# A change to a kernel

A Trainium2 kernel in raw Bass. Each change is traced through the code before it is run; then its result is given, and at the end why.

## The inputs

From the reference program:

~~~python
kernel_name = 'mk_decoder_preln_d2_seqx_r4_464df0'
~~~

The reference program's inputs, by name, type and shape:

~~~text
x: float32 [2, 512, 256]
ctx_1024: float32 [2, 1024, 256]
L0_attn_scale1: float32 [256]
L0_attn_scale2: float32 [256]
L0_attn_gamma: float32 [256]
L0_attn_qkv_w: float32 [768, 256]
L0_attn_proj_w: float32 [256, 256]
L0_attn_proj_b: float32 [256]
L0_attn_conv1_w: float32 [512, 256]
L0_attn_conv1_b: float32 [512]
L0_attn_conv2_w: float32 [256, 512]
L0_attn_conv2_b: float32 [256]
L0_xattn_Wq: float32 [256, 256]
L0_xattn_Wk: float32 [256, 256]
L0_ffn_w_gate: float32 [1024, 256]
L0_ffn_w_up: float32 [1024, 256]
L0_ffn_w_down: float32 [256, 1024]
L1_attn_q_w: float32 [256, 256]
L1_attn_q_b: float32 [256]
L1_attn_k_w: float32 [256, 256]
L1_attn_k_b: float32 [256]
L1_attn_v_w: float32 [256, 256]
L1_attn_v_b: float32 [256]
L1_attn_o_w: float32 [256, 256]
L1_attn_o_b: float32 [256]
L1_xattn_Wq: float32 [256, 256]
L1_xattn_bq: float32 [256]
L1_xattn_Wk: float32 [256, 256]
L1_xattn_bk: float32 [256]
L1_xattn_Wv: float32 [256, 256]
L1_xattn_bv: float32 [256]
L1_xattn_Wo: float32 [256, 256]
L1_xattn_bo: float32 [256]
L1_ffn_base_W: float32 [256, 256]
L1_ffn_base_b: float32 [256]
L1_ffn_disc_mu: float32 [8, 256]
L1_ffn_disc_sigma: float32 [8, 256]
L1_ffn_down_W: float32 [8, 256, 64]
L1_ffn_down_b: float32 [8, 64]
L1_ffn_up_W: float32 [8, 64, 256]
L1_ffn_up_b: float32 [8, 256]
L1_ffn_conv_W: float32 [8, 256, 256]
L1_ffn_conv_b: float32 [8, 256]
~~~

## The kernel

This version passes the check below. Parts that the changes do not touch are left out, as marked.

~~~python
from contextlib import ExitStack
import numpy as np
import concourse.bass as bass
from concourse import mybir
P = 128
B, S, D = 2, 512, 256
SC = 1024
H, DH = 16, 16
T = B * S // P
TB = S // P
CT = B * SC // P
CTB = SC // P
C = D // P
HC = P // DH
HID = 512
MC = HID // P
INNER = 1024
KC = INNER // P
E, R = 8, 64
K_TOP = 64
NTOP = K_TOP // 8
NBLK = 16
BLK = SC // NBLK
PAIRS = B * H * TB // 2
V1 = DH + 1
I32 = mybir.dt.int32
KV = P + HC
AUG = DH + 2
F32 = mybir.dt.float32
BF16 = mybir.dt.bfloat16
U32 = mybir.dt.uint32
ALU = mybir.AluOpType
ACT = mybir.ActivationFunctionType
AX = mybir.AxisListType
LN_EPS = 1e-5
RMS_GAIN = 16.0 + 1e-6
ROUND = 12582912.0
MARK = -3.0e38
MASKED = -1.0e30
def decoder(nc, t):
    with ExitStack() as ctx:
        def sb(name, shape, dt=F32):
            return ctx.enter_context(nc.sbuf_tensor(name, shape, dt))
        sems = {}
        def sem(name):
            if name not in sems:
                sems[name] = ctx.enter_context(nc.semaphore(name))
            return sems[name]
        bank = [ctx.enter_context(nc.psum_tensor(f"bank{i}", [P, 512], F32)) for i in range(2)]
        wide = [ctx.enter_context(nc.psum_tensor(f"wide{i}", [P, 1024], F32)) for i in range(3)]
        def half(i, j):
            return wide[i][:, 512 * j:512 * j + 512]
# ... lines 53 to 79 left out
        rows = {n: sb("r_" + n, [1, k]) for n, k in
                {"proj_b": D, "conv2_b": D, "av_b": D, "ao_b": D, "lkv_b": 2 * D, "lo_b": D,
                 "base_b": D}.items()}
        gamma = sb("gamma", [P, D])
        vB = sb("vB", [P, B * H * CTB * V1])
        w_mean = sb("w_mean", [P, 3])
        w_scale = sb("w_scale", [P, 3])
        w_abs = sb("w_abs", [P, 3])
        gate_out = sb("gate_out", [P, TB])
        bq_dram = nc.dram_tensor("bq_dram", [B * H * DH, S], F32, kind="Internal").ap()
        bk_dram = nc.dram_tensor("bk_dram", [B * H * DH, SC], F32, kind="Internal").ap()
        dq_dram = nc.dram_tensor("dq_dram", [B * H * DH, S], F32, kind="Internal").ap()
        dk_dram = nc.dram_tensor("dk_dram", [B * H * DH, S], F32, kind="Internal").ap()
        WORK = 18560
        work = sb("work", [P, WORK])
        class Area:
            def __init__(self):
                self.at = 0
            def take(self, *shape, dt=F32):
                n = int(np.prod(shape))
                words = n if dt != BF16 else (n + 1) // 2
                ap = work[:, self.at:self.at + words]
                self.at += words
                assert self.at <= WORK, self.at
                if dt != F32:
                    ap = ap.bitcast(dt)
                if len(shape) > 1:
                    lab = "abcd"[:len(shape)]
                    ap = ap.rearrange(f"p ({' '.join(lab)}) -> p {' '.join(lab)}",
                                      **{k: v for k, v in zip(lab, shape)})
                return ap
# ... lines 111 to 113 left out
        a_v = a.take(T, C, P + 1)
        a_kv = a.take(B, C, KV)
        a_den = a.take(2, C, HC)
        a_z = a.take(C, HC)
        a_x1 = a.take(T, D)
        a_tmp = a.take(2, D)
        a_hT = a.take(MC, T * P)
        w_raw = [vB[:, 0:C * INNER], vB[:, C * INNER:2 * C * INNER], a.take(C * INNER)]
        b = Area()
        b_q = b.take(2, S)
        b_k = b.take(2, SC)
        b_s = b.take(4, SC)
        b_e = b.take(4, SC)
        b_z = b.take(4, SC)
        b_sgn = b.take(2, SC, dt=BF16)
        b_m = b.take(2, SC, dt=BF16)
        b_proj = b_z[:, 0, :].rearrange("p (a n) -> p a n", a=2)
        b_pT = yT
        b_o = y[:].rearrange("p t d -> p (t d)")
        b_cand = b.take(2, NBLK * 8)
        b_m8 = b.take(2, 8)
        b_f8 = b.take(2, 8)
        b_g8 = b.take(2, 8)
        b_neg = b.take(2)
        b_te = b.take(2)
        b_cnt = b.take(2, 2)
        b_least = b.take(2)
        b_bad = b.take(2)
        b_flagf = b.take(1)
        b_flag = b.take(1, dt=I32)
        b_all = b.take(4, 2)
        b_den = b.take(2)
        b_r = b.take(2)
        g_max = b.take(2, NTOP, 8)
        g_neg = b.take(2, 1)
        g_all = b.take(2, 1)
        g_top = b.take(2, 1)
        g_den = b.take(2, 1)
        g_r = b.take(2, 1)
# ... lines 153 to 211 left out
        f_idx = f.take(8, dt=U32)
        f_down = f.take(B, C, R)
        f_up = f.take(B, D)
        f_conv = f.take(B, C, D)
        f_db = f.take(B)
        f_ub = f.take(B, C)
        f_cb = f.take(B, D)
        f_hT = f.take(T * P)
        f_aT = f.take(C, T * P)
        below = sb("below", [P, 8])
        def wait(eng, name, value):
            if not (isinstance(value, int) and value <= 0):
                eng.wait_ge(sem(name), value)
        def back(i, j, n):
            if n <= j:
                return i, j - n
            if isinstance(i, int) and i == 0:
                return None
            return i - 1, j - n + 4
        block = ctx.enter_context(nc.Block())
        LNS = ["A", "B", "C", "D", "E", "F"]
        @block.sync
        def _(sp):
            sp.dma_start(x[:], t["x"]).then_inc(sem("x_loaded"), 16)
            for n, ap in (("ident", ident), ("blockmask", blockmask), ("headmask", headmask),
                          ("causal", causal), ("below", below)):
                sp.dma_start(ap[:], t[n]).then_inc(sem("const_loaded"), 16)
            for n in ("scale1", "scale2", "conv1_b", "aq_b", "ak_b", "lq_b"):
                sp.dma_start(cols[n][:], t[n]).then_inc(sem("const_loaded"), 16)
            for n in ("proj_b", "conv2_b", "av_b", "ao_b", "lkv_b", "lo_b", "base_b"):
                sp.dma_start(rows[n][:], t[n]).then_inc(sem("const_loaded"), 16)
            sp.dma_start(gamma[:], t["gamma"].broadcast_to([P, D])).then_inc(sem("const_loaded"), 16)
            sp.dma_start(w["qkvT"][:], t["qkvT"]).then_inc(sem("w_A"), 16)
            sp.dma_start(w["projT"][:], t["projT"]).then_inc(sem("w_A"), 16)
            sp.dma_start(w["conv1T"][:], t["conv1T"]).then_inc(sem("w_A"), 16)
            sp.dma_start(conv2T[:], t["conv2T"]).then_inc(sem("w_A"), 16)
            for n, name in enumerate(("gateT", "upT", "downT")):
                sp.dma_start(w_raw[n], t[name]).then_inc(sem("w_raw_loaded"), 16)
            sp.dma_start(ctxT[:], t["ctxT"]).then_inc(sem("w_B"), 16)
            sp.dma_start(w["xkT"][:], t["xkT"]).then_inc(sem("w_B"), 16)
            sp.dma_start(w["xqT"][:], t["xqT"]).then_inc(sem("w_B"), 16)
            for n in ("aqT", "akT", "avT", "aoT", "lqT", "lkvT", "loT", "baseT"):
                sp.dma_start(w[n][:], t[n]).then_inc(sem("w_DEF"), 16)
            sp.wait_ge(sem("w_rounded"), 2)
            sp.dma_start(vB[:], t["ctxV"]).then_inc(sem("w_B"), 16)
            for g in range(C * B):
                cc, bb = g // B, g % B
                sp.wait_ge(sem("b_q_proj"), g + 1)
                sp.dma_start(bq_dram[(bb * C + cc) * P:(bb * C + cc + 1) * P, :],
                             b_proj[:, g % 2, :]).then_inc(sem(f"b_q_stored{g % 2}"), 16)
            for g in range(C * B * 2):
                cc, bb, hh = g // (2 * B), g // 2 % B, g % 2
                sp.wait_ge(sem("b_k_proj"), g + 1)
                sp.dma_start(bk_dram[(bb * C + cc) * P:(bb * C + cc + 1) * P, 512 * hh:512 * hh + 512],
                             b_proj[:, g % 2, :]).then_inc(sem(f"b_k_stored{g % 2}"), 16)
            for g in range(2):
                sp.wait_ge(sem(f"b_q_stored{g}"), 16 * C * B // 2)
                sp.wait_ge(sem(f"b_k_stored{g}"), 16 * C * B)
            def load_b(u, at, name):
                sp.dma_start(b_q[0:DH, u, :], bq_dram[bass.ds(at, DH), :]).then_inc(sem(f"{name}{u}_loaded"), 16)
                sp.dma_start(b_k[0:DH, u, :], bk_dram[bass.ds(at, DH), :]).then_inc(sem(f"{name}{u}_loaded"), 16)
            for name, scored in (("b_head", "b_scores"), ("g_head", "g_scores")):
                def stage_heads():
                    for u in range(2):
                        load_b(u, u * DH, name)
                    with sp.Fori(0, B * H // 2 - 1) as i:
                        for u in range(2):
                            sp.wait_ge(sem(scored), i * (2 * TB) + (u + 1) * TB)
                            load_b(u, (i * 2 + (2 + u)) * DH, name)
                if name == "b_head":
                    stage_heads()
                else:
                    sp.wait_ge(sem("b_flag"), 1)
                    with sp.If(sp.value_load(b_flag[0:1, 0:1], min_val=0, max_val=2 * P) > 0):
                        stage_heads()
            sp.wait_ge(sem("c_added"), T)
            for u in range(2):
                sp.dma_start(d_q[DH:AUG, u, :], t["alibi_q"]).then_inc(sem(f"d_head{u}_loaded"), 16)
            for g in range(C * B):
                cc, bb = g // B, g % B
# ... lines 292 to 296 left out
            sp.wait_ge(sem("d_k_stored"), 16 * C * B)
            def load_d(u, at, ah):
                sp.dma_start(d_q[0:DH, u, :], dq_dram[bass.ds(at, DH), :]).then_inc(sem(f"d_head{u}_loaded"), 16)
                sp.dma_start(d_k[0:DH, u, :], dk_dram[bass.ds(at, DH), :]).then_inc(sem(f"d_head{u}_loaded"), 16)
                sp.dma_start(d_k[DH:AUG, u, :], t["alibi_k"][bass.ds(ah, 2), :]).then_inc(sem(f"d_head{u}_loaded"), 16)
            for u in range(2):
                load_d(u, u * DH, u * 2)
# ... lines 304 to 311 left out
            for bb in range(B):
                k = sp.value_load(f_idx[bb:bb + 1, 0:1], min_val=0, max_val=E - 1)
                sp.dma_start(f_down[:, bb], t["down"][bass.ds(k, 1)].rearrange("a p c r -> p (a c) r")).then_inc(sem("f_expert_loaded"), 16)
                sp.dma_start(f_up[0:R, bb], t["up"][bass.ds(k, 1)].rearrange("a r d -> (a r) d")).then_inc(sem("f_expert_loaded"), 16)
                sp.dma_start(f_conv[:, bb], t["convT"][bass.ds(k, 1)].rearrange("a p c d -> p (a c) d")).then_inc(sem("f_expert_loaded"), 16)
                sp.dma_start(f_db[0:R, bb:bb + 1], t["down_b"][bass.ds(k, 1)].rearrange("a r o -> (a r) o")).then_inc(sem("f_expert_loaded"), 16)
                sp.dma_start(f_ub[:, bb], t["up_b"][bass.ds(k, 1)].rearrange("a p c -> p (a c)")).then_inc(sem("f_expert_loaded"), 16)
                sp.dma_start(f_cb[0:1, bb], t["conv_b"][bass.ds(k, 1)]).then_inc(sem("f_expert_loaded"), 16)
            for tt in range(T):
                sp.wait_ge(sem("f_added"), tt + 1)
# ... lines 322 to 324 left out
        def _(pe):
            def transposes(src, n, dst_banks=bank):
                for tt in range(T):
                    pe.wait_ge(sem("y_ready"), n * T + tt + 1)
                    if tt >= 2:
                        pe.wait_ge(sem("yT_ready"), n * T + tt - 1)
                    for cc in range(C):
                        last = nc.tensor.transpose(dst_banks[tt % 2][:, cc * P:(cc + 1) * P],
                                                   src(tt, cc), ident[:])
                    last.then_inc(sem("y_turned"), 1)
            def tile_of(buf):
                return lambda tt, cc: buf[:, tt, cc * P:(cc + 1) * P]
            def channels_out(dst, wT, col, srcT, tok, n, k=C):
                for ic in range(k):
                    last = nc.tensor.matmul(dst, wT[:, ic, col:col + P], srcT[:, ic, tok:tok + n],
                                            start=(ic == 0), stop=(ic == k - 1))
                return last
            def tokens_out(dst, srcT, tt, wT, lo, n, bias=None, k=C):
                for ic in range(k):
                    last = nc.tensor.matmul(dst, srcT[:, ic, tt * P:(tt + 1) * P], wT[:, ic, lo:lo + n],
                                            start=(ic == 0), stop=(ic == k - 1 and bias is None))
                if bias is not None:
                    last = nc.tensor.matmul(dst, ones[0:1, 0:P], bias, start=False, stop=True)
                return last
# ... lines 349 to 372 left out
            pe.wait_ge(sem("w_abs"), 1)
            nc.tensor.matmul(half(0, 0)[:, 0:3], ones[:], w_abs[:], start=True, stop=True).then_inc(sem("w_abs_ps"), 1)
            for tt in range(T):
                pe.wait_ge(sem("a_kvsum"), tt // TB + 1)
# ... lines 377 to 401 left out
                if tt >= 2:
                    pe.wait_ge(sem("a_added"), tt - 1)
                tokens_out(half(2, tt % 2)[:, 0:D], a_hT, tt, conv2T, 0, D, rows["conv2_b"][:], k=MC).then_inc(sem("a_mlp_ps"), 1)
            transposes(tile_of(y), 3)
            pe.wait_ge(sem("w_B"), 64)
            pe.wait_ge(sem("yT_ready"), 4 * T)
            for g in range(C * B):
                cc, bb = g // B, g % B
                if g >= 2:
                    pe.wait_ge(sem("b_q_proj"), g - 1)
                channels_out(half(0, g % 2), w["xqT"], cc * P, yT, bb * S, S).then_inc(sem("b_q_ps"), 1)
            for g in range(C * B * 2):
                cc, bb, hh = g // (2 * B), g // 2 % B, g % 2
                if g >= 2:
                    pe.wait_ge(sem("b_k_proj"), g - 1)
                channels_out(half(1, g % 2), w["xkT"], cc * P, ctxT, bb * SC + 512 * hh, 512).then_inc(sem("b_k_ps"), 1)
            pe.wait_ge(sem("b_k_proj"), C * B * 2)
            def b_scores(i, j, k):
                u, qt = j // 2 % 2, 2 * (j % 2)
                if qt == 0 and k == 0:
                    pe.wait_ge(sem(f"b_head{u}_loaded"), i * 32 + (32 + 32 * (j // 4)))
                wait(pe, "b_s_copied", i * 8 + (2 * j + k - 1))
                for hh in range(2):
                    last = nc.tensor.matmul(wide[k][:, 512 * hh:512 * hh + 512],
                                            b_q[0:DH, u, (qt + k) * P:(qt + k + 1) * P],
                                            b_k[0:DH, u, 512 * hh:512 * hh + 512], start=True, stop=True)
                last.then_inc(sem("b_scores"), 1)
            def b_turn(i, j, k):
                n = 2 * j + k
                pe.wait_ge(sem("b_weights"), i * 8 + (n + 1))
                for hh in range(2):
                    wait(pe, "b_pT", i * 16 + (2 * n - 1 + hh))
                    for kt in range(CTB // 2 * hh, CTB // 2 * (hh + 1)):
                        last = nc.tensor.transpose(wide[2][:, kt * P:(kt + 1) * P],
                                                   b_z[:, n % 4, kt * P:(kt + 1) * P], ident[:])
                    last.then_inc(sem("b_tr"), 1)
            def b_attend(i, j):
                wait(pe, "b_out", i * 4 + (j - 1))
                for k in range(2):
                    n = 2 * j + k
                    for kt in range(CTB):
                        if kt % (CTB // 2) == 0:
                            pe.wait_ge(sem("b_pT"), i * 16 + (2 * n + kt // (CTB // 2) + 1))
                        last = nc.tensor.matmul(bank[j % 2][:, k * V1:(k + 1) * V1], b_pT[:, k, kt * P:(kt + 1) * P],
                                                vB[:, bass.ds((i * 2 + j // 2) * (CTB * V1) + kt * V1, V1)],
                                                start=(kt == 0), stop=(kt == CTB - 1))
                last.then_inc(sem("b_o_ps"), 1)
            def b_slot(i, j, more=True):
                old = back(i, j, 2)
                for k in range(2):
                    if more:
                        b_scores(i, j + 1, k)
                for k in range(2):
                    if old:
                        b_turn(*old, k)
                if old:
                    b_attend(*old)
# ... lines 459 to 469 left out
            pe.wait_ge(sem("b_bad"), 1)
            pe.wait_ge(sem("b_out"), PAIRS)
            nc.tensor.matmul(bank[0][:, 0:2], ones[:], b_bad, start=True, stop=True).then_inc(sem("b_bad_ps"), 1)
            pe.wait_ge(sem("b_flag"), 1)
            with pe.If(pe.value_load(b_flag[0:1, 0:1], min_val=0, max_val=2 * P) > 0):
                with pe.Fori(0, B * H // 2) as i:
                    def scores(j):
                        u, qt = j // TB, j % TB
                        if qt == 0:
                            pe.wait_ge(sem(f"g_head{u}_loaded"), i * 32 + 32)
                        if j >= 2:
                            pe.wait_ge(sem("g_s_copied"), i * 8 + (j - 1))
                        for hh in range(2):
                            last = nc.tensor.matmul(wide[j % 2][:, 512 * hh:512 * hh + 512],
                                                    b_q[0:DH, u, qt * P:(qt + 1) * P],
                                                    b_k[0:DH, u, 512 * hh:512 * hh + 512], start=True, stop=True)
                        last.then_inc(sem("g_scores"), 1)
                    def weights_out(j):
                        u = j // TB
                        pe.wait_ge(sem("g_probs"), i * 8 + (j + 1))
                        if j >= 1:
                            pe.wait_ge(sem("g_pT"), i * 8 + j)
                        for kt in range(CTB):
                            last = nc.tensor.transpose(wide[2][:, kt * P:(kt + 1) * P],
                                                       b_s[:, 2:4][:, j % 2, kt * P:(kt + 1) * P], ident[:])
                        last.then_inc(sem("g_p_tr"), 1)
                        pe.wait_ge(sem("g_pT"), i * 8 + (j + 1))
                        if j >= 1:
                            pe.wait_ge(sem("g_o"), i * 8 + j)
                        for kt in range(CTB):
                            last = nc.tensor.matmul(bank[0][:, 0:DH], b_pT[:, j % 2, kt * P:(kt + 1) * P],
                                                    vB[:, bass.ds((i * 2 + u) * (CTB * V1) + kt * V1, DH)],
                                                    start=(kt == 0), stop=(kt == CTB - 1))
                        last.then_inc(sem("g_o_ps"), 1)
# ... lines 504 to 558 left out
            def d_scores(i, j):
                u = j % 2
                pe.wait_ge(sem(f"d_head{u}_loaded"), i * 48 + (64 + 48 * (j // 2)))
                for qt in range(TB):
                    n = (qt + 1) * P
                    wait(pe, "d_s", i * 8 + (TB * (j - 1) + qt + 1))
                    nc.tensor.matmul(half(qt // 2, qt % 2)[:, 0:n], d_q[0:AUG, u, qt * P:(qt + 1) * P],
                                     d_k[0:AUG, u, 0:n], start=True, stop=True).then_inc(sem("d_scores"), 1)
            def d_attend(i, j):
                def times_values(qt):
                    pe.wait_ge(sem("d_pT"), i * 8 + (TB * j + qt + 1))
                    for kt in range(qt + 1):
                        last = nc.tensor.matmul(bank[j % 2][:, qt * V1:(qt + 1) * V1], d_pT[:, qt % 2, kt * P:(kt + 1) * P],
                                                d_v[:, bass.ds((i * 2 + j) * (TB * V1) + kt * V1, V1)],
                                                start=(kt == 0), stop=(kt == qt))
                    return last
# ... lines 575 to 586 left out
            def d_slots(i, last=False):
                for j in range(2):
                    if not (last and j == 1):
                        d_scores(i, j + 1)
                    d_attend(i, j)
# ... lines 592 to 687 left out
        def _(act):
            def roots(n):
                act.wait_ge(sem("ln_var"), n)
                nc.scalar.activation(sd[:], var[:], ACT.Sqrt).then_inc(sem("ln_sd"), 1)
            def copy_T(n, scales=None):
                for tt in range(T):
                    act.wait_ge(sem("y_turned"), n * T + tt + 1)
                    if scales is None:
                        nc.scalar.activation(yT[:, :, tt * P:(tt + 1) * P],
                                             bank[tt % 2][:, 0:D].rearrange("p (c n) -> p c n", c=C),
                                             ACT.Copy).then_inc(sem("yT_ready"), 1)
                    else:
                        nc.scalar.activation(yT[:, 0, tt * P:(tt + 1) * P], bank[tt % 2][:, 0:P], ACT.Copy,
                                             scale=cols[scales][:, 0:1])
                        nc.scalar.activation(yT[:, 1, tt * P:(tt + 1) * P], bank[tt % 2][:, P:D], ACT.Copy,
                                             scale=cols[scales][:, 1:2]).then_inc(sem("yT_ready"), 1)
            act.wait_ge(sem("const_loaded"), 16 * 19)
            roots(1)
# ... lines 706 to 714 left out
            for g in range(C * B):
# ... lines 716 to 719 left out
                nc.scalar.activation(a_qT[:, cc, bb * S:(bb + 1) * S], sq[:, g % 2, :], ACT.Exp,
                                     scale=-0.5).then_inc(sem("a_qT"), 1)
            for tt in range(T):
                act.wait_ge(sem("a_kv_ps"), tt + 1)
# ... lines 724 to 728 left out
                act.wait_ge(sem("act_sq"), T + C * B + tt + 1)
                nc.scalar.activation(a_k[:, tt, :], sq[:, tt % 2, 0:D], ACT.Exp, scale=-0.5).then_inc(sem("a_kv"), 1)
            copy_T(1)
            for tt in range(T):
# ... lines 733 to 740 left out
            copy_T(2, "scale2")
            for g in range(MC * B):
                m, bb = g // B, g % B
                act.wait_ge(sem("a_h_ps"), g + 1)
                nc.scalar.activation(a_hT[:, m, bb * S:(bb + 1) * S], half(1, g % 2), ACT.Gelu,
                                     bias=cols["conv1_b"][:, m:m + 1]).then_inc(sem("a_hT"), 1)
            act.wait_ge(sem("w_rounded"), 3)
            roots(2)
            copy_T(3)
            for g in range(C * B):
                act.wait_ge(sem("b_q_ps"), g + 1)
                if g >= 2:
                    act.wait_ge(sem(f"b_q_stored{g % 2}"), 16 * (g // 2))
                nc.scalar.activation(b_proj[:, g % 2, :], half(0, g % 2), ACT.Copy, scale=DH ** -0.5).then_inc(sem("b_q_proj"), 1)
            for g in range(2):
                act.wait_ge(sem(f"b_q_stored{g}"), 16 * C * B // 2)
            for g in range(C * B * 2):
                act.wait_ge(sem("b_k_ps"), g + 1)
                if g >= 2:
                    act.wait_ge(sem(f"b_k_stored{g % 2}"), 16 * (g // 2))
                nc.scalar.activation(b_proj[:, g % 2, :], half(1, g % 2), ACT.Copy).then_inc(sem("b_k_proj"), 1)
            def b_copy(i, j, k):
                act.wait_ge(sem("b_scores"), i * 8 + (2 * j + k + 1))
                nc.scalar.activation(b_s[:, (2 * j + k) % 4, :], wide[k][:], ACT.Copy).then_inc(sem("b_s_copied"), 1)
            def b_exp(i, j):
                act.wait_ge(sem("b_cand"), i * 4 + (j + 1))
                for k in range(2):
                    n = (2 * j + k) % 4
                    wait(act, "b_weights", i * 8 + (2 * j + k - 3))
                    nc.scalar.activation(b_e[:, n, :], b_s[:, n, :], ACT.Exp, bias=b_neg[:, k:k + 1],
                                         accum_out=b_all[:, j, k:k + 1]).then_inc(sem("b_exp"), 1)
            def b_signs(i, j):
# ... lines 773 to 780 left out
                for k in range(2):
                    act.wait_ge(sem("b_signs"), i * 8 + (2 * j + k + 1))
                    wait(act, "b_z", i * 8 + (2 * j + k - 1))
                    nc.scalar.activation(b_m[:, k, :], b_sgn[:, k, :], ACT.Relu,
                                         accum_out=b_cnt[:, j % 2, k:k + 1]).then_inc(sem("b_mask"), 1)
            def b_weights(i, j, k):
                n = 2 * j + k
                for hh in range(2):
                    act.wait_ge(sem("b_tr"), i * 16 + (2 * n + hh + 1))
                    if k == 0 and hh == 0:
                        wait(act, "b_o_ps", i * 4 + j)
                    nc.scalar.activation(b_pT[:, k, 512 * hh:512 * hh + 512], half(2, hh), ACT.Copy).then_inc(sem("b_pT"), 1)
            def b_slot(i, j, now=True, more=True):
                old = back(i, j, 2)
                for k in range(2):
                    if more:
                        b_copy(i, j + 1, k)
                if now:
                    b_exp(i, j)
                for k in range(2):
                    if old:
                        b_weights(*old, k)
                if now:
                    b_signs(i, j)
# ... lines 805 to 813 left out
            for j in range(2):
                b_slot(PAIRS // 4, j, now=False, more=False)
            act.wait_ge(sem("b_flag"), 1)
            with act.If(act.value_load(b_flag[0:1, 0:1], min_val=0, max_val=2 * P) > 0):
                with act.Fori(0, B * H // 2) as i:
# ... lines 819 to 846 left out
                act.wait_ge(sem("d_k_ps"), g + 1)
# ... lines 848 to 850 left out
            def d_exp(i, j, qt):
                n = (qt + 1) * P
                if qt == 0:
                    act.wait_ge(sem("d_neg"), i * 2 + (j + 1))
                wait(act, "d_p_tr", i * 8 + (TB * (j - 2) + qt + 1))
                nc.scalar.activation(d_p[:, j % 2, qt, 0:n], d_s[:, j % 2, qt, 0:n], ACT.Exp,
                                     bias=d_neg[:, j % 2, qt:qt + 1]).then_inc(sem("d_p"), 1)
            def d_weights(i, j, qt):
                n = (qt + 1) * P
                act.wait_ge(sem("d_p_tr"), i * 8 + (TB * j + qt + 1))
                if qt < 2:
                    wait(act, "d_o_ps", i * 2 + j)
                else:
                    act.wait_ge(sem("d_pv"), i * 6 + (3 * j + qt - 1))
                nc.scalar.activation(d_pT[:, qt % 2, 0:n], half(2, qt % 2)[:, 0:n], ACT.Copy).then_inc(sem("d_pT"), 1)
            def d_slots(i, last=False):
                for j in range(2):
                    for qt in range(TB):
                        d_weights(i, j, qt)
                        if not (last and j == 1):
                            d_exp(i, j + 1, qt)
# ... lines 872 to 928 left out
            def b_below(i, j):
                for k in range(2):
                    n = (2 * j + k) % 4
                    wait(pool, "b_tr", i * 16 + 2 * (2 * j + k - 3))
                    pool.wait_ge(sem("b_mask"), i * 8 + (2 * j + k + 1))
                    nc.gpsimd.tensor_tensor(b_z[:, n, :], b_e[:, n, :], b_m[:, k, :], ALU.mult).then_inc(sem("b_z"), 1)
            def b_chosen(i, j):
                for k in range(2):
                    n = (2 * j + k) % 4
                    pool.wait_ge(sem("b_final"), i * 8 + (2 * j + k + 1))
                    nc.gpsimd.tensor_tensor(b_z[:, n, :], b_e[:, n, :], b_z[:, n, :], ALU.subtract).then_inc(sem("b_weights"), 1)
            def b_slot(i, j, now=True):
                old = back(i, j, 2)
                if old:
                    b_chosen(*old)
                if now:
                    b_below(i, j)
# ... lines 946 to 953 left out
        def _(dve):
            steps = [0]
            def link(ins):
                steps[0] += 1
                ins.then_inc(sem("dve_step"), 1)
                dve.wait_ge(sem("dve_step"), steps[0])
            def gate(k=0):
                nc.vector.tensor_copy(gate_out[:, k:k + 1], w_abs[:, 0:1])
            def layer_norm(n, dst, done):
                for tt in range(T):
                    ins = nc.vector.bn_stats(bn[:, tt, :], x[:, tt, :])
                link(ins)
                for tt in range(T):
                    ins = nc.vector.bn_aggr(mv[:, tt, :], bn[:, tt, :])
                link(ins)
                nc.vector.tensor_scalar(var[:], mv[:, :, 1], LN_EPS, None, ALU.add).then_inc(sem("ln_var"), 1)
                dve.wait_ge(sem("ln_sd"), n)
                link(nc.vector.reciprocal(rstd[:], sd[:]))
                for tt in range(T):
                    nc.vector.tensor_scalar(dst[:, tt, :], x[:, tt, :], mv[:, tt, 0:1], rstd[:, tt:tt + 1],
                                            ALU.subtract, ALU.mult).then_inc(sem(done), 1)
            def rms_scale(src, n):
                dve.wait_ge(sem("a_norm"), n)
                link(nc.vector.reciprocal(rstd[:], sd[:]))
                link(nc.vector.tensor_scalar(rstd[:], rstd[:], RMS_GAIN, None, ALU.mult))
                for tt in range(T):
                    nc.vector.tensor_scalar(y[:, tt, :], src[:, tt, :], rstd[:, tt:tt + 1], None,
                                            ALU.mult).then_inc(sem("y_ready"), 1)
# ... lines 982 to 1014 left out
            for tt in range(T):
                dve.wait_ge(sem("a_proj_ps"), tt + 1)
                link(nc.vector.tensor_tensor(a_tmp[:, tt % 2, :], half(0, tt % 2)[:, 0:D], gamma[:], ALU.mult))
                nc.vector.tensor_tensor(a_x1[:, tt, :], a_tmp[:, tt % 2, :], xin[:, tt, :], ALU.add).then_inc(sem("a_x1"), 1)
            rms_scale(a_x1, 2)
            for n, wq in enumerate((wq_gate, wq_up, wq_down)):
                dve.wait_ge(sem("w_whole"), n + 1)
                nc.vector.tensor_scalar(wq[:].rearrange("p a b -> p (a b)"), w_raw[n], 1.0, -1.0,
                                        ALU.min, ALU.max).then_inc(sem("w_rounded"), 1)
            for tt in range(T):
                dve.wait_ge(sem("a_mlp_ps"), tt + 1)
                link(nc.vector.tensor_tensor(a_tmp[:, tt % 2, :], half(2, tt % 2)[:, 0:D], gamma[:], ALU.mult))
                link(nc.vector.tensor_tensor(a_tmp[:, tt % 2, :], a_tmp[:, tt % 2, :], a_x1[:, tt, :], ALU.add))
                ins = nc.vector.tensor_tensor(x[:, tt, :], x[:, tt, :], a_tmp[:, tt % 2, :], ALU.add)
                ins.then_inc(sem("a_added"), 1)
            dve.wait_ge(sem("a_added"), T)
            layer_norm(2, y, "y_ready")
            step = [0]
            def stepped(ins):
                step[0] += 1
                ins.then_inc(sem("b_step"), 1)
                return step[0]
            def after(value):
                dve.wait_ge(sem("b_step"), value)
            def b_candidates(i, j):
                wait(dve, "b_te", i * 4 + j)
                dve.wait_ge(sem("b_s_copied"), i * 8 + (2 * j + 2))
# ... lines 1042 to 1048 left out
                after(there[1])
                nc.vector.tensor_reduce(b_neg, b_cand[:, :, 0:NBLK * 8:8], AX.X, ALU.max, negate=True).then_inc(sem("b_cand"), 1)
                cut = there
                for r in range(NTOP - 1):
# ... lines 1053 to 1060 left out
                    if r < NTOP - 2:
                        for k in range(2):
                            after(found[k])
                            cut[k] = stepped(nc.vector.match_replace(b_cand[:, k, :], b_m8[:, k, :], b_cand[:, k, :], MARK))
            def b_slot(i, j, now=True):
                if step[0]:
                    after(step[0])
# ... lines 1068 to 1075 left out
                if one:
                    i1, j1 = one
                    dve.wait_ge(sem("b_z"), i1 * 8 + (2 * j1 + 2))
                    gate(1)
                    for k in range(2):
# ... lines 1081 to 1097 left out
                if one:
                    for k in range(2):
                        n = (2 * j1 + k) % 4
                        after(kept[k])
                        nc.vector.match_replace(b_z[:, n, :], b_g8[:, k, :], b_z[:, n, :], 0.0).then_inc(sem("b_final"), 1)
                if three:
                    after(inv)
# ... lines 1105 to 1109 left out
                b_slot(0, j)
            with dve.Fori(1, PAIRS // 4) as i:
                for j in range(4):
                    b_slot(i, j)
            for j in range(3):
                b_slot(PAIRS // 4, j, now=False)
            dve.wait_ge(sem("b_out"), PAIRS)
            nc.vector.tensor_scalar(b_bad, b_least, float(SC - K_TOP), None, ALU.is_lt).then_inc(sem("b_bad"), 1)
            dve.wait_ge(sem("b_bad_ps"), 1)
            link(nc.vector.tensor_reduce(b_flagf, bank[0][:, 0:2], AX.X, ALU.add))
            nc.vector.tensor_copy(b_flag, b_flagf).then_inc(sem("b_flag"), 1)
            dve.wait_ge(sem("b_flag"), 1)
            with dve.If(dve.value_load(b_flag[0:1, 0:1], min_val=0, max_val=2 * P) > 0):
                DS = 2 * NTOP + 2
                with dve.Fori(0, B * H // 2) as i:
                    def chain(ins, k):
                        ins.then_inc(sem("g_step"), 1)
                        dve.wait_ge(sem("g_step"), k)
                    def top(j):
                        s, z, m8 = b_s[:, j % 2, :], b_z[:, j % 2, :], g_max[:, j % 2]
# ... lines 1130 to 1140 left out
                    def probs(j):
                        dve.wait_ge(sem("g_exp"), i * 8 + (j + 1))
                        if j >= 2:
                            dve.wait_ge(sem("g_p_tr"), i * 8 + (j - 1))
                        nc.vector.scalar_tensor_tensor(out=b_s[:, 2:4][:, j % 2, :], in0=b_z[:, j % 2, :], scalar=MARK,
                                                       in1=b_e[:, j % 2, :], op0=ALU.is_equal, op1=ALU.mult,
                                                       accum_out=g_top[:, j % 2, :]).then_inc(sem("g_probs"), 1)
                        dve.wait_ge(sem("g_probs"), i * 8 + (j + 1))
                        chain(nc.vector.scalar_tensor_tensor(out=g_den[:, j % 2, :], in0=g_all[:, j % 2, :], scalar=1e-9,
                                                             in1=g_top[:, j % 2, :], op0=ALU.mult, op1=ALU.add), DS - 1)
                        chain(nc.vector.reciprocal(g_r[:, j % 2, :], g_den[:, j % 2, :]), DS)
                    def out(j):
                        dve.wait_ge(sem("g_o_ps"), i * 8 + (j + 1))
                        nc.vector.tensor_scalar(b_o[:, bass.ds((i * 8 + j) * DH, DH)], bank[0][:, 0:DH],
                                                g_r[:, j % 2, :], None, ALU.mult).then_inc(sem("g_o"), 1)
# ... lines 1156 to 1163 left out
            for tt in range(T):
                xv = x[:, tt, :].rearrange("p (h e) -> p h e", h=H)
                nc.vector.tensor_tensor(xv, xv, o4[:, tt // TB, :, tt % TB, :], ALU.add).then_inc(sem("b_added"), 1)
            dve.wait_ge(sem("b_added"), T)
            layer_norm(3, y, "c_y")
            dve.wait_ge(sem("c_y"), T)
            def absmax(dst, src):
                return nc.vector.tensor_reduce(dst, src, AX.X, ALU.max, apply_absolute_value=True)
            link(absmax(c_am, y[:]))
# ... lines 1173 to 1178 left out
            def xq_T(tt):
                dve.wait_ge(sem("c_xq_tr"), tt + 1)
                nc.vector.tensor_scalar(c_qT[:, :, tt * P:(tt + 1) * P],
                                        bank[tt % 2][:, 0:P].bitcast(BF16).rearrange("p (c n) -> p c n", c=C),
                                        127.0, -128.0, ALU.min, ALU.max).then_inc(sem("c_xqT"), 1)
# ... lines 1184 to 1228 left out
            def d_row_max(i, j):
                for qt in range(TB):
                    n = (qt + 1) * P
                    dve.wait_ge(sem("d_scores"), i * 8 + (TB * j + qt + 1))
                    wait(dve, "d_p", i * 8 + (TB * (j - 2) + qt + 1))
                    gate(qt)
                    nc.vector.tensor_tensor_reduce(out=d_s[:, j % 2, qt, 0:n], in0=half(qt // 2, qt % 2)[:, 0:n],
                                                   in1=causal[:, S - n:S], scale=1.0, scalar=MARK, op0=ALU.add,
                                                   op1=ALU.max, accum_out=d_max[:, j % 2, qt:qt + 1]).then_inc(sem("d_s"), 1)
                dve.wait_ge(sem("d_s"), i * 8 + (TB * j + TB))
                nc.vector.tensor_scalar(d_neg[:, j % 2, :], d_max[:, j % 2, :], -1.0, None, ALU.mult).then_inc(sem("d_neg"), 1)
            def d_output(i, j):
                dve.wait_ge(sem("d_o_ps"), i * 2 + (j + 1))
                ps = bank[j % 2][:, 0:TB * V1].rearrange("p (q v) -> p q v", q=TB)
                nc.vector.reciprocal(d_r[:, j % 2, :], ps[:, :, DH]).then_inc(sem("d_r"), 1)
                dve.wait_ge(sem("d_r"), i * 2 + (j + 1))
                nc.vector.tensor_tensor(d_o[:, bass.ds((i * 2 + j) * (TB * DH), TB * DH)].rearrange("p (q e) -> p q e", q=TB),
                                        ps[:, :, 0:DH], d_r[:, j % 2, :].unsqueeze(2).broadcast_to([P, TB, DH]),
                                        ALU.mult).then_inc(sem("d_o"), 1)
            def d_slots(i, first=False, last=False):
                for j in range(2):
                    if not (last and j == 1):
                        d_row_max(i, j + 1)
                    if not (first and j == 0):
                        if j == 0:
                            d_output(i - 1, 1)
                        else:
                            d_output(i, 0)
# ... lines 1257 to 1267 left out
            def add_to_x(ready, banks, done):
                for tt in range(T):
                    dve.wait_ge(sem(ready), tt + 1)
                    nc.vector.tensor_tensor(x[:, tt, :], banks(tt % 2)[:, 0:D], x[:, tt, :], ALU.add).then_inc(sem(done), 1)
                dve.wait_ge(sem(done), T)
# ... lines 1273 to 1334 left out
def kernel(**inputs):
    import concourse.bacc as bacc
    from concourse.bass_utils import run_bass_kernel_spmd
    def arr(name):
        return np.asarray(inputs[name])
    def keep(a):
        return np.ascontiguousarray(a)
    def tiles(a):
        return keep(a.reshape(-1, P, a.shape[-1]).transpose(1, 0, 2))
    def wT(*names):
        return tiles(np.concatenate([arr(n) for n in names], 0).T)
    def col(name):
        return keep(arr(name).reshape(-1, P).T)
    def row(*names):
        return keep(np.concatenate([arr(n) for n in names]).reshape(1, -1))
# ... lines 1350 to 1356 left out
    a = {
# ... lines 1358 to 1363 left out
        "alibi_k": keep(np.tile(alibi_k.astype(np.float32), (B, 1, 1)).reshape(B * H * 2, S)),
# ... lines 1365 to 1389 left out
    t = {n: nc.dram_tensor("in_" + n, v.shape, mybir.dt.from_np(v.dtype), kind="ExternalInput").ap()
         for n, v in a.items()}
    t["out"] = nc.dram_tensor("out", (P, T, D), F32, kind="ExternalOutput").ap()
# ... lines 1393 to 1396 left out
~~~

## The check

Each version is built for the chip and then run in the instruction-level simulator with its race detector on. The run must end, and the outputs must be finite and agree with the reference within bounds. A version can fail by a data race, a semaphore race, a deadlock, NaN or inf, wrong values, a read of memory that it has not written, or a refusal by the build. The simulator fills memory that was never written with NaN and refuses most reads of bytes that still belong to an earlier tile.

## Change 1, to the kernel above

~~~diff
--- before.py
+++ after.py
@@ -25,6 +25,9 @@
 V1 = DH + 1
 I32 = mybir.dt.int32
 KV = P + HC
+PARTS_Q = ((0, 0, 3), (3, 1, 3), (6, 2, 2))
+PARTS_K = ((0, 3), (3, 3), (6, 2))
+HEAD_DMAS = 16 * (len(PARTS_Q) + len(PARTS_K))
 AUG = DH + 2
 F32 = mybir.dt.float32
 BF16 = mybir.dt.bfloat16
@@ -86,8 +89,8 @@
         w_scale = sb("w_scale", [P, 3])
         w_abs = sb("w_abs", [P, 3])
         gate_out = sb("gate_out", [P, TB])
-        bq_dram = nc.dram_tensor("bq_dram", [B * H * DH, S], F32, kind="Internal").ap()
-        bk_dram = nc.dram_tensor("bk_dram", [B * H * DH, SC], F32, kind="Internal").ap()
+        bq_dram = nc.dram_tensor("bq_dram", [3, B * H * DH, S], BF16, kind="Internal").ap()
+        bk_dram = nc.dram_tensor("bk_dram", [3, B * H * DH, SC], BF16, kind="Internal").ap()
         dq_dram = nc.dram_tensor("dq_dram", [B * H * DH, S], F32, kind="Internal").ap()
         dk_dram = nc.dram_tensor("dk_dram", [B * H * DH, S], F32, kind="Internal").ap()
         WORK = 18560
@@ -120,14 +123,16 @@
         a_hT = a.take(MC, T * P)
         w_raw = [vB[:, 0:C * INNER], vB[:, C * INNER:2 * C * INNER], a.take(C * INNER)]
         b = Area()
-        b_q = b.take(2, S)
-        b_k = b.take(2, SC)
+        b_q = b.take(2, S, dt=BF16)
+        b_k = b.take(2, SC, dt=BF16)
         b_s = b.take(4, SC)
         b_e = b.take(4, SC)
         b_z = b.take(4, SC)
         b_sgn = b.take(2, SC, dt=BF16)
         b_m = b.take(2, SC, dt=BF16)
-        b_proj = b_z[:, 0, :].rearrange("p (a n) -> p a n", a=2)
+        b_part = (b_z.rearrange("p a n -> p (a n)")[:, 0:3 * 512].bitcast(BF16)
+                  .rearrange("p (g a n) -> p g a n", g=2, a=3))
+        b_rest = b_z[:, 2, :].rearrange("p (g n) -> p g n", g=2)
         b_pT = yT
         b_o = y[:].rearrange("p t d -> p (t d)")
         b_cand = b.take(2, NBLK * 8)
@@ -139,8 +144,6 @@
         b_cnt = b.take(2, 2)
         b_least = b.take(2)
         b_bad = b.take(2)
-        b_flagf = b.take(1)
-        b_flag = b.take(1, dt=I32)
         b_all = b.take(4, 2)
         b_den = b.take(2)
         b_r = b.take(2)
@@ -218,6 +221,8 @@
         f_cb = f.take(B, D)
         f_hT = f.take(T * P)
         f_aT = f.take(C, T * P)
+        b_flagf = sb("b_flagf", [P, 1])
+        b_flag = sb("b_flag", [P, 1], I32)
         below = sb("below", [P, 8])
         def wait(eng, name, value):
             if not (isinstance(value, int) and value <= 0):
@@ -254,22 +259,25 @@
                 sp.dma_start(w[n][:], t[n]).then_inc(sem("w_DEF"), 16)
             sp.wait_ge(sem("w_rounded"), 2)
             sp.dma_start(vB[:], t["ctxV"]).then_inc(sem("w_B"), 16)
-            for g in range(C * B):
-                cc, bb = g // B, g % B
-                sp.wait_ge(sem("b_q_proj"), g + 1)
-                sp.dma_start(bq_dram[(bb * C + cc) * P:(bb * C + cc + 1) * P, :],
-                             b_proj[:, g % 2, :]).then_inc(sem(f"b_q_stored{g % 2}"), 16)
-            for g in range(C * B * 2):
-                cc, bb, hh = g // (2 * B), g // 2 % B, g % 2
-                sp.wait_ge(sem("b_k_proj"), g + 1)
-                sp.dma_start(bk_dram[(bb * C + cc) * P:(bb * C + cc + 1) * P, 512 * hh:512 * hh + 512],
-                             b_proj[:, g % 2, :]).then_inc(sem(f"b_k_stored{g % 2}"), 16)
+            for g in range(C * B * 3):
+                gk = g - C * B
+                if gk < 0:
+                    chunk = g % B * C + g // B
+                    dst = bq_dram[:, chunk * P:(chunk + 1) * P, :]
+                else:
+                    chunk, hh = gk // 2 % B * C + gk // (2 * B), gk % 2
+                    dst = bk_dram[:, chunk * P:(chunk + 1) * P, 512 * hh:512 * hh + 512]
+                sp.wait_ge(sem("b_part3"), g + 1)
+                sp.dma_start(dst.rearrange("a r s -> r a s"), b_part[:, g % 2]).then_inc(sem(f"b_stored{g % 2}"), 16)
             for g in range(2):
-                sp.wait_ge(sem(f"b_q_stored{g}"), 16 * C * B // 2)
-                sp.wait_ge(sem(f"b_k_stored{g}"), 16 * C * B)
+                sp.wait_ge(sem(f"b_stored{g}"), 16 * C * B * 3 // 2)
             def load_b(u, at, name):
-                sp.dma_start(b_q[0:DH, u, :], bq_dram[bass.ds(at, DH), :]).then_inc(sem(f"{name}{u}_loaded"), 16)
-                sp.dma_start(b_k[0:DH, u, :], bk_dram[bass.ds(at, DH), :]).then_inc(sem(f"{name}{u}_loaded"), 16)
+                for lo, a, n in PARTS_Q:
+                    sp.dma_start(b_q[lo * DH:(lo + n) * DH, u, :],
+                                 bq_dram[a:a + 1, bass.ds(at, DH), :].broadcast_to([n, DH, S])).then_inc(sem(f"{name}{u}_loaded"), 16)
+                for lo, n in PARTS_K:
+                    sp.dma_start(b_k[lo * DH:(lo + n) * DH, u, :],
+                                 bk_dram[0:n, bass.ds(at, DH), :]).then_inc(sem(f"{name}{u}_loaded"), 16)
             for name, scored in (("b_head", "b_scores"), ("g_head", "g_scores")):
                 def stage_heads():
                     for u in range(2):
@@ -408,23 +416,23 @@
             for g in range(C * B):
                 cc, bb = g // B, g % B
                 if g >= 2:
-                    pe.wait_ge(sem("b_q_proj"), g - 1)
+                    pe.wait_ge(sem("b_rest"), g - 1)
                 channels_out(half(0, g % 2), w["xqT"], cc * P, yT, bb * S, S).then_inc(sem("b_q_ps"), 1)
             for g in range(C * B * 2):
                 cc, bb, hh = g // (2 * B), g // 2 % B, g % 2
                 if g >= 2:
-                    pe.wait_ge(sem("b_k_proj"), g - 1)
+                    pe.wait_ge(sem("b_rest"), C * B + g - 1)
                 channels_out(half(1, g % 2), w["xkT"], cc * P, ctxT, bb * SC + 512 * hh, 512).then_inc(sem("b_k_ps"), 1)
-            pe.wait_ge(sem("b_k_proj"), C * B * 2)
+            pe.wait_ge(sem("b_rest"), C * B * 3)
             def b_scores(i, j, k):
                 u, qt = j // 2 % 2, 2 * (j % 2)
                 if qt == 0 and k == 0:
-                    pe.wait_ge(sem(f"b_head{u}_loaded"), i * 32 + (32 + 32 * (j // 4)))
+                    pe.wait_ge(sem(f"b_head{u}_loaded"), i * HEAD_DMAS + HEAD_DMAS * (1 + j // 4))
                 wait(pe, "b_s_copied", i * 8 + (2 * j + k - 1))
                 for hh in range(2):
                     last = nc.tensor.matmul(wide[k][:, 512 * hh:512 * hh + 512],
-                                            b_q[0:DH, u, (qt + k) * P:(qt + k + 1) * P],
-                                            b_k[0:DH, u, 512 * hh:512 * hh + 512], start=True, stop=True)
+                                            b_q[:, u, (qt + k) * P:(qt + k + 1) * P],
+                                            b_k[:, u, 512 * hh:512 * hh + 512], start=True, stop=True)
                 last.then_inc(sem("b_scores"), 1)
             def b_turn(i, j, k):
                 n = 2 * j + k
@@ -476,13 +484,13 @@
                     def scores(j):
                         u, qt = j // TB, j % TB
                         if qt == 0:
-                            pe.wait_ge(sem(f"g_head{u}_loaded"), i * 32 + 32)
+                            pe.wait_ge(sem(f"g_head{u}_loaded"), i * HEAD_DMAS + HEAD_DMAS)
                         if j >= 2:
                             pe.wait_ge(sem("g_s_copied"), i * 8 + (j - 1))
                         for hh in range(2):
                             last = nc.tensor.matmul(wide[j % 2][:, 512 * hh:512 * hh + 512],
-                                                    b_q[0:DH, u, qt * P:(qt + 1) * P],
-                                                    b_k[0:DH, u, 512 * hh:512 * hh + 512], start=True, stop=True)
+                                                    b_q[:, u, qt * P:(qt + 1) * P],
+                                                    b_k[:, u, 512 * hh:512 * hh + 512], start=True, stop=True)
                         last.then_inc(sem("g_scores"), 1)
                     def weights_out(j):
                         u = j // TB
@@ -747,18 +755,18 @@
             act.wait_ge(sem("w_rounded"), 3)
             roots(2)
             copy_T(3)
-            for g in range(C * B):
-                act.wait_ge(sem("b_q_ps"), g + 1)
+            def b_split1(g):
+                act.wait_ge(sem("b_q_ps" if g < C * B else "b_k_ps"), g + 1 if g < C * B else g - C * B + 1)
                 if g >= 2:
-                    act.wait_ge(sem(f"b_q_stored{g % 2}"), 16 * (g // 2))
-                nc.scalar.activation(b_proj[:, g % 2, :], half(0, g % 2), ACT.Copy, scale=DH ** -0.5).then_inc(sem("b_q_proj"), 1)
-            for g in range(2):
-                act.wait_ge(sem(f"b_q_stored{g}"), 16 * C * B // 2)
-            for g in range(C * B * 2):
-                act.wait_ge(sem("b_k_ps"), g + 1)
-                if g >= 2:
-                    act.wait_ge(sem(f"b_k_stored{g % 2}"), 16 * (g // 2))
-                nc.scalar.activation(b_proj[:, g % 2, :], half(1, g % 2), ACT.Copy).then_inc(sem("b_k_proj"), 1)
+                    act.wait_ge(sem(f"b_stored{g % 2}"), 16 * (g // 2))
+                nc.scalar.activation(b_part[:, g % 2, 0, :], half(0 if g < C * B else 1, g % 2), ACT.Copy,
+                                     scale=DH ** -0.5 if g < C * B else 1.0).then_inc(sem("b_part1"), 1)
+            b_split1(0)
+            for g in range(C * B * 3):
+                if g + 1 < C * B * 3:
+                    b_split1(g + 1)
+                act.wait_ge(sem("b_rest"), g + 1)
+                nc.scalar.activation(b_part[:, g % 2, 1, :], b_rest[:, g % 2, :], ACT.Copy).then_inc(sem("b_part2"), 1)
             def b_copy(i, j, k):
                 act.wait_ge(sem("b_scores"), i * 8 + (2 * j + k + 1))
                 nc.scalar.activation(b_s[:, (2 * j + k) % 4, :], wide[k][:], ACT.Copy).then_inc(sem("b_s_copied"), 1)
@@ -1029,6 +1037,20 @@
                 ins.then_inc(sem("a_added"), 1)
             dve.wait_ge(sem("a_added"), T)
             layer_norm(2, y, "y_ready")
+            def b_split3(g):
+                dve.wait_ge(sem("b_part2"), g + 1)
+                nc.vector.tensor_tensor(b_part[:, g % 2, 2, :], b_rest[:, g % 2, :], b_part[:, g % 2, 1, :],
+                                        ALU.subtract).then_inc(sem("b_part3"), 1)
+            for g in range(C * B * 3):
+                if g >= 2:
+                    b_split3(g - 2)
+                    dve.wait_ge(sem("b_part3"), g - 1)
+                dve.wait_ge(sem("b_part1"), g + 1)
+                nc.vector.scalar_tensor_tensor(out=b_rest[:, g % 2, :], in0=half(0 if g < C * B else 1, g % 2),
+                                               scalar=DH ** -0.5 if g < C * B else 1.0, in1=b_part[:, g % 2, 0, :],
+                                               op0=ALU.mult, op1=ALU.subtract).then_inc(sem("b_rest"), 1)
+            for g in range(C * B * 3 - 2, C * B * 3):
+                b_split3(g)
             step = [0]
             def stepped(ins):
                 step[0] += 1
@@ -1116,8 +1138,8 @@
             dve.wait_ge(sem("b_out"), PAIRS)
             nc.vector.tensor_scalar(b_bad, b_least, float(SC - K_TOP), None, ALU.is_lt).then_inc(sem("b_bad"), 1)
             dve.wait_ge(sem("b_bad_ps"), 1)
-            link(nc.vector.tensor_reduce(b_flagf, bank[0][:, 0:2], AX.X, ALU.add))
-            nc.vector.tensor_copy(b_flag, b_flagf).then_inc(sem("b_flag"), 1)
+            link(nc.vector.tensor_reduce(b_flagf[:], bank[0][:, 0:2], AX.X, ALU.add))
+            nc.vector.tensor_copy(b_flag[:], b_flagf[:]).then_inc(sem("b_flag"), 1)
             dve.wait_ge(sem("b_flag"), 1)
             with dve.If(dve.value_load(b_flag[0:1, 0:1], min_val=0, max_val=2 * P) > 0):
                 DS = 2 * NTOP + 2
~~~

### Trace

1. Hunks in the diff's order.
- Constants: `PARTS_Q`, `PARTS_K`, `HEAD_DMAS = 16 * (3 + 3) = 96`.
- `bq_dram`, `bk_dram`: BF16, with a leading dimension of 3.
- `b_q`, `b_k`: BF16. `b_proj` is replaced by `b_part` and `b_rest`, both inside `b_z`.
- `b_flagf`, `b_flag`: out of `work`, into tensors of their own.
- SP: one store loop of 12 trips on `b_part3`, `b_stored0/1`; `load_b` issues six DMAs.
- PE: waits on `b_rest`, head waits in units of 96, 128-row operands in both score paths.
- ACT: `b_split1`, then the second part; semaphores `b_part1`, `b_part2`.
- DVE: `b_rest` and `b_split3` before the candidate loop; the flag writes use the new tensors.

2. Layout of `work`. `b_q` now takes 512 words and `b_k` 1024, against 1024 and 2048, so everything after, up to `b_bad`, moves down 1536 words. `b_s` is at 1536, `b_e` at 5632, `b_z` at 9728 to 13824, `b_sgn` to 14848, `b_m` to 15872. `b_part` covers words 0 to 1535 of `b_z`: 3072 bf16 = 2 × 3 × 512. `b_rest` covers words 2048 to 3071 of `b_z`. They are disjoint. The area shrinks, and the two flag tensors add only 8 bytes of data per partition.

3. Does the shifted overlay meet live data of phase a? The printed takes of `a` total 11360 words; three lines before them are left out. Wherever `a_hT` lies, its reader is the PE in `tokens_out`, which precedes `transposes(tile_of(y), 3)` and the `b_q_ps` increments. DVE also waits for every `a_mlp_ps` before writing `b_rest`. `w_raw[2]` is read by DVE before `w_rounded` reaches 3, and ACT executes `act.wait_ge(sem("w_rounded"), 3)`. `a_x1` and `a_tmp` are read by DVE before `a_added` reaches T. Old readers are therefore finished.

4. Could a phase c write hit `b_flag` before another engine loads it? The shift would have brought it lower in `work`. The separate tensor removes that question: DVE writes `b_flag[:]` and increments `b_flag`, and the printed loads on SP, PE and ACT follow `wait_ge(sem("b_flag"), 1)`. The same name and indices are read.

5. PE against PSUM readers. q projection g=2 writes `half(0, 0)` after `b_rest` ≥ 1, which means DVE has read g=0. DVE's read followed `b_part1` ≥ 1, so ACT has read it too. For k, local g=2 is global 6 and waits for `b_rest` ≥ 4+2-1 = 5, which covers global 4, the previous user of `half(1, 0)`. The last, local 7, waits for 10, covering global 9. `b_scores` starts after 12. ACT at g+1 and DVE at g touch opposite halves, which are different 2 KiB banks, so the Trainium skill's bank × quadrant collision does not arise. Both use half(1, ·) from global 4, matching the PE.

6. First trips. ACT runs `b_split1(0)`, `b_split1(1)`, then waits for `b_rest` ≥ 1. DVE g=0 needs only `b_part1` ≥ 1 and writes `b_rest[0]`; g=1 writes `b_rest[1]`. ACT writes part 1 of slot 0 (`b_part2` = 1). Next `b_split1(2)` waits for `b_stored0` ≥ 16. DVE at g=2 has called `b_split3(0)` before asking for `b_part1` ≥ 3, so `b_part3` = 1 and SP stores slot 0. There is no cycle.

7. Middle trip: ACT at g=5 runs `b_split1(6)`, needing `b_stored0` ≥ 48, the stores of 0, 2 and 4. Store 4 needs `b_part3` ≥ 5, given by DVE at g=6 through `b_split3(4)`, which needs `b_part2` ≥ 5, already made by ACT at g=4. DVE reaches g=6 because `b_part1` ≥ 6 came from ACT's trip 4. PE's global 6 needs `b_rest` ≥ 5, also made. Last trip: ACT g=11 has no further split and waits for `b_rest` ≥ 12; DVE then runs `b_split3(10)` and `(11)` on `b_part2` ≥ 11 and 12. SP waits for 16*12//2 = 96 on each stored semaphore, six stores each.

8. Is anything overwritten early? DVE's `b_rest[g%2]` is rewritten after `b_part2` ≥ g-1 (ACT's read finished) and `b_part3` ≥ g-1 (DVE's own read finished). That second wait puts DVE's rewrite behind its own read without resting on program order. Parts 0 and 1 are rewritten after ACT's stored wait. Part 2 is rewritten after `b_part2` ≥ g+1, which follows that ACT wait. At a DMA, `b_part3` implies `b_part2`, `b_rest` and `b_part1`, so all three parts are complete.

9. Could one stored semaphore be filled by two DMAs in flight? Store g=2 follows ACT's wait for `b_stored0` ≥ 16, so at most one per parity is open. The head semaphores collect six DMAs, but PE asks for the full 96, 192 and so on, and the next load to u waits for that head's scores. A partial fill cannot satisfy it, consistent with the Trainium skill's DMA page, where only the full count means data landed. At j=4 the wait is i*96+192, the second load for u=0.

10. Addresses. g=1: chunk 1%2*2+0 = 2, equal to bb*C+cc. gk=5: 5//2%2*2 + 5//4 = 1, with cc=1, bb=0; equal. Destination viewed as r a s is [128, 3, 512], matching `b_part[:, g % 2]`. Both sides are BF16, so no cast is asked of SP's queue.

11. Are all 128 rows written? Q blocks 0–2 hold part 0, 3–5 part 1, 6–7 part 2: rows 0–47, 48–95, 96–127. K blocks hold 0,1,2 / 0,1,2 / 0,1 on the same rows. The dot product sums every pair except part 2 by part 2, of relative size near 2^-32. The DRAM side is [3, 16, S] and the SBUF side [48, S]: same element order and count, partitions in dim 0 only. Whether the builder takes unequal ranks is not shown; the counts agree.

12. Operands. `scalar_tensor_tensor` has one PSUM input and one SBUF input; outputs are in SBUF. Scale 0.25 is exact, so `b_rest` is the true remainder of the bf16 rounding. The score matmul has bf16 on both sides, 128 × 128 stationary, 512 moving, and fp32 output in one bank. The fallback path reads the same `b_q`, `b_k` with waits i*96+96 after its own six loads.

13. Is `b_z` reused too soon? GpSimd writes it after `b_mask`, which follows scores, which follow the head loads, which follow both waits for 96. The stores are done by then, and DVE's last `b_split3` precedes store 11. Parts of `b_slot`, `b_signs` and `b_candidates` are left out; no verdict rests on them.

14. Weighing: no race, cycle or wrong count was found. The riskiest new access is the rewrite of `b_part` and `b_rest` slots, closed by `act.wait_ge(sem(f"b_stored{g % 2}"), 16 * (g // 2))` and `dve.wait_ge(sem("b_part3"), g - 1)`. The residual doubt is the unequal DMA ranks in `load_b` and rounding near the top-64 cut. The forecast is a pass.

Verdict before the run: it passes the check (chance of passing: 83 in 100).

### Result

The version passed the check.

## Why change 1 passed

A near version failed with a data race:

~~~text
RaceCondition: Single-core race (core 0)
WRITE(work) without proper synchronization with prior op READ(work) which is SP_sequencer instruction #432, but this WRITE is only synchronized with SP_sequencer instructions through #429.
Prior Instruction I-201 :  SP TensorLoad wait:S[b_flag]>=1 out=[R[SP_tmp_load_work_200]] in=[dt.int32@work_set+16189:[[18560, 1], [1, 1]]] 
Current Instruction I-3950 : ACT Activation wait:S[d_k_ps]>=1 out=[dt.float32@work_set+16000:[[18560, 128], [1, 512]]] in=[dt.float32@wide0_set+512:[[1024, 128], [1, 512]], dt.float32@c_ak_b_set:[[2, 128], [1, 1]], 1, 0] func=ActivationFunctionType.Identity  update:S[d_k_proj]++1
~~~

From that version to this one:

~~~diff
--- before.py
+++ after.py
@@ -145,6 +145,4 @@
         b_least = b.take(2)
         b_bad = b.take(2)
-        b_flagf = b.take(1)
-        b_flag = b.take(1, dt=I32)
         b_all = b.take(4, 2)
         b_den = b.take(2)
@@ -224,4 +222,6 @@
         f_hT = f.take(T * P)
         f_aT = f.take(C, T * P)
+        b_flagf = sb("b_flagf", [P, 1])
+        b_flag = sb("b_flag", [P, 1], I32)
         below = sb("below", [P, 8])
         def wait(eng, name, value):
@@ -1139,6 +1139,6 @@
             nc.vector.tensor_scalar(b_bad, b_least, float(SC - K_TOP), None, ALU.is_lt).then_inc(sem("b_bad"), 1)
             dve.wait_ge(sem("b_bad_ps"), 1)
-            link(nc.vector.tensor_reduce(b_flagf, bank[0][:, 0:2], AX.X, ALU.add))
-            nc.vector.tensor_copy(b_flag, b_flagf).then_inc(sem("b_flag"), 1)
+            link(nc.vector.tensor_reduce(b_flagf[:], bank[0][:, 0:2], AX.X, ALU.add))
+            nc.vector.tensor_copy(b_flag[:], b_flagf[:]).then_inc(sem("b_flag"), 1)
             dve.wait_ge(sem("b_flag"), 1)
             with dve.If(dve.value_load(b_flag[0:1, 0:1], min_val=0, max_val=2 * P) > 0):
~~~

In the near version the easiest place to break was `b_flag`. Counting the printed takes with `b_q` and `b_k` in BF16 puts `b_flagf` at word 16188 of `work` and `b_flag` at 16189. With F32 operands they would stand 1536 words higher, at 17724 and 17725.

The message names SP's load of `work_set+16189` (I-201) and ACT's write of words 16000 to 16511 (I-3950), which increments `d_k_proj`. `b_flag` lies inside that range; its F32 address of 17725 does not. The higher address kept this pair apart in the passing kernel.

ACT's own wait on `b_flag` proves that DVE wrote the flag. It does not prove that SP has read it: the message says the write is synchronized with SP only through #429, while the read is #432. The rule, from the message, is that an overwrite must be ordered after every reader, on each engine.

`b_flag = sb("b_flag", [P, 1], I32)` takes the flag out of the memory that phase d reuses. DVE writes `b_flag[:]`, and the printed `value_load` lines read the same name after `b_flag` reaches 1. The near version differs only in this placement and in the `[:]` forms that go with it, and this version passed.

On a chip. No chip run of this version is shown, and a pass in the simulator leaves that open.

The trace in hindsight. Step 4 decided it: it asked whether the shift lets a later write reach `b_flag` before another engine loads it, and closed that with the separate tensor. It spoke of phase c, while the run shows a phase d write, and it did not compute the addresses 16189 and 17725. Step 14 named other slots as the riskiest access, though step 4 held the place that had failed. The pass settles both doubts left open in steps 11 and 14 for this check: the unequal DMA ranks were accepted, and rounding near the top-64 cut stayed within bounds. Step 13 touched left-out code and said that no verdict rested on it.

To carry over. When shrinking buffers in an overlaid work area moves a flag that several engines load, compute its new address and check each later writer of those words against every engine's load, since a writer's own wait on the flag's semaphore does not show that the other engines have read it.
